# A change to a kernel

A Trainium2 kernel in Tile for eight cores. Each change is traced through the code before it is run; then its result is given, and at the end why.

## The inputs

From the reference program:

~~~python
kernel_name = 'mk_early_fusion_d1_tok_img2048_r4_1f2298'
~~~

The reference program's inputs, by name, type and shape, before any split over the cores:

~~~text
x: bfloat16 [8, 256, 64, 2]
txt: bfloat16 [8, 128, 512]
L0_tok_log_dt: bfloat16 [256]
L0_tok_log_w_real: bfloat16 [256, 64]
L0_tok_w_imag: bfloat16 [256, 64]
L0_attn_W_to_kv: bfloat16 [128, 512]
L0_attn_W_compress: bfloat16 [64, 128]
L0_attn_ln_gamma: bfloat16 [64]
L0_attn_ln_beta: bfloat16 [64]
L0_attn_W_q_comp: bfloat16 [64, 64]
L0_attn_W_kv_comp: bfloat16 [128, 64]
L0_attn_W_comp2lat: bfloat16 [128, 64]
L0_attn_W_out_res: bfloat16 [512, 128]
L0_attn_b_out_res: bfloat16 [512]
L0_ffn_gate_weight: bfloat16 [8, 512]
L0_ffn_gate_w: bfloat16 [8, 352, 512]
L0_ffn_up_w: bfloat16 [8, 352, 512]
L0_ffn_down_w: bfloat16 [8, 512, 352]
L0_ffn_sh_gate_w: bfloat16 [704, 512]
L0_ffn_sh_up_w: bfloat16 [704, 512]
L0_ffn_sh_down_w: bfloat16 [512, 704]
~~~

## The kernel

This version passes the check below. Parts that the changes do not touch are left out, as marked.

~~~python
import math
import ml_dtypes
import numpy as np
from concourse import mybir
BF = mybir.dt.bfloat16
F32 = mybir.dt.float32
AF = mybir.ActivationFunctionType
ALU = mybir.AluOpType
AX = mybir.AxisListType
GROUPS = [list(range(8))]
ALL = ("core_a", "core_b", "hbm")
T = 384
TOK = 256
HS = 32
D = 512
F = 352
FS = 704
NE = 8
MAGIC = 12582912.0
def input_shard_spec():
    return {
        "x": (None, ALL, None, None),
# ... lines 23 to 33 left out
def _bf(a):
    return np.ascontiguousarray(np.asarray(a, np.float32)).astype(ml_dtypes.bfloat16)
# ... lines 36 to 77 left out
CB = {}
# ... lines 79 to 82 left out
CBW = _o
def kernel(tc, ins, outs):
# ... lines 85 to 87 left out
    C = {k: nc.inline_tensor(v, name="cst_" + k) for k, v in _consts().items()}
    LNEXP = "natural_log_exp_and_others"
    with tc.sbuf_pool(name="sb", bufs=1) as sb, tc.psum_pool(name="ps", bufs=8) as pp:
        sa_cm = tc.tile_pool(name="sa", bufs=1)
        sa = sa_cm.__enter__()
        def st(shape, dt, name):
            return sb.tile(shape, dt, name=name)
        def sx(shape, dt, name, tag=None):
            return sa.tile(shape, dt, name=name, tag=tag or name)
        def ps(name, dt=F32, cols=None):
            cols = cols or (512 if dt == F32 else 1024)
            return pp.tile([128, cols], dt, name=name, tag="ps")
        act.preload_act_table_set(LNEXP)
# ... lines 101 to 107 left out
        A = sx([98, 128], BF, "A")
# ... lines 109 to 111 left out
        sp.dma_start(out=identf[:], in_=C["identf"][:, :])
        ident = st([128, 128], BF, "ident")
        sp.dma_start(out=ident[:], in_=C["ident"][:, :])
        xs = sx([128, 2, 64, 2], BF, "xs")
        xf = ins["x"][:, :, :, :].rearrange("(t c) h n r -> t (c h) (n r)", t=2)
# ... lines 117 to 121 left out
        su_n = sx([88, 512], BF, "su_n")
        dn_n = sx([64, NE, F], BF, "dn_n")
        sd_n = sx([64, FS], BF, "sd_n")
        pool.dma_start(out=sg_n[:], in_=ins["L0_ffn_sh_gate_w"][:, :])
        pool.dma_start(out=su_n[:], in_=ins["L0_ffn_sh_up_w"][:, :])
        for t, nm in ((wg_n, "L0_ffn_gate_w"), (wu_n, "L0_ffn_up_w")):
            pool.dma_start(out=t[:, 0:2, :], in_=ins[nm][0, 0:256, :].rearrange("(a p) d -> p a d", p=128))
            pool.dma_start(out=t[0:96, 2, :], in_=ins[nm][0, 256:352, :])
        pool.dma_start(out=dn_n[:], in_=ins["L0_ffn_down_w"][:, :, :].rearrange("e h f -> h e f"))
        pool.dma_start(out=sd_n[:], in_=ins["L0_ffn_sh_down_w"][:, :])
        wkv = sx([128, 512], BF, "wkv")
        sp.dma_start(out=wkv[:], in_=ins["L0_attn_W_to_kv"][:, :])
        wcp = sx([64, 128], BF, "wcp")
        sp.dma_start(out=wcp[:], in_=ins["L0_attn_W_compress"][:, :])
        cbt = st([128, CBW], BF, "cbt")
        sp.dma_start(out=cbt[:], in_=C["cb"][:, :])
        K_ = {n: cbt[:, a:b] for n, (a, b) in CB.items()}
        txn = sx([128, 512], BF, "txn")
        sp.dma_start(out=txn[:], in_=ins["txt"][0, :, :])
        wq = sx([64, 64], BF, "wq")
        sp.dma_start(out=wq[:], in_=ins["L0_attn_W_q_comp"][:, :])
        wkvc = sx([128, 64], BF, "wkvc")
        sp.dma_start(out=wkvc[:], in_=ins["L0_attn_W_kv_comp"][:, :])
        gb = sx([128, 2, 64], BF, "gb")
        for j, nm in enumerate(("L0_attn_ln_gamma", "L0_attn_ln_beta")):
            sp.dma_start(out=gb[:, j], in_=ins[nm][:].unsqueeze(0).to_broadcast([128, 64]))
        wc2 = sx([128, 64], BF, "wc2")
        sp.dma_start(out=wc2[:], in_=ins["L0_attn_W_comp2lat"][:, :])
        wor = sx([128, 4, 128], BF, "wor")
        sp.dma_start(out=wor[:], in_=ins["L0_attn_W_out_res"][:, :].rearrange("(a p) f -> p a f", p=128))
        wo = st([65, 512], BF, "wo")
        sp.dma_start(out=wo[64:65, :], in_=ins["L0_attn_b_out_res"][:].rearrange("(p f) -> p f", p=1))
        b4 = sx([128, 4], BF, "b4")
        sp.dma_start(out=b4[:], in_=ins["L0_attn_b_out_res"][:].rearrange("(p f) -> p f", f=4))
        gw_n = sx([8, 512], BF, "gw_n")
        sp.dma_start(out=gw_n[:], in_=ins["L0_ffn_gate_weight"][:, :])
        with tc.manual_schedule(engines={mybir.EngineType.PE, mybir.EngineType.Activation, mybir.EngineType.DVE, mybir.EngineType.Pool}):
# ... lines 159 to 162 left out
            dtp = sx([32, 1], F32, "dtp")
            dve.tensor_scalar(out=dtp[:], in0=dt_[:], scalar1=1.0 / (2 * math.pi), scalar2=None, op0=ALU.mult)
            def dup(ap, n=32):
                return ap.unsqueeze(2).to_broadcast([n, 64, 2])
            def dd(ap):
                return ap.rearrange("p (n r) -> p n r", r=2)
            S_ = sx([64, 128], BF, "S_")
# ... lines 170 to 172 left out
            dve.tensor_copy(out=sh_[:], in_=sg[:])
            act.copy(out=dd(S_[0:32, :]), in_=dup(sh_[:]))
            dve.tensor_tensor(out=dd(S_[32:64, :]), in0=dup(sg[:]), in1=dup(sh_[:]), op=ALU.subtract)
            ph = sx([32, 64], F32, "ph")
            hi = sx([32, 64], BF, "hi")
            r1 = sx([32, 64], F32, "r1")
            mid = sx([32, 64], BF, "mid")
            dve.tensor_scalar(out=ph[:], in0=wim[:], scalar1=dtp[:, 0:1], scalar2=None, op0=ALU.mult)
            dve.tensor_copy(out=hi[:], in_=ph[:])
            act.copy(out=dd(A[0:32, :]), in_=dup(hi[:]))
            dve.tensor_tensor(out=r1[:], in0=ph[:], in1=hi[:], op=ALU.subtract)
            dve.tensor_copy(out=mid[:], in_=r1[:])
            act.copy(out=dd(A[32:64, :]), in_=dup(mid[:]))
            dve.tensor_tensor(out=dd(A[64:96, :]), in0=dup(r1[:]), in1=dup(mid[:]), op=ALU.subtract)
            sga, sgk = ps("sga"), ps("sgk")
            pe.matmul(sga[:, 0:512], lhsT=S_[:], rhs=kx[0:64, 0, 0:512], start=True, stop=True)
            pe.matmul(sgk[:, 0:288], lhsT=S_[:], rhs=kx[0:64, 0, 512:800], start=True, stop=True)
            xa = [ps("xa0"), ps("xa1")]
            xk = [ps("xk0"), ps("xk1")]
            for j in range(2):
                pe.matmul(xa[j][:, 0:512], lhsT=A[:], rhs=kx[:, j, 0:512], start=True, stop=True)
            for j in range(2):
                pe.matmul(xk[j][:, 0:288], lhsT=A[:], rhs=kx[:, j, 512:800], start=True, stop=True)
            mg = sx([128, 24, HS], BF, "mg")
            mgo = sx([128, HS], F32, "mgo")
            mgf = mg[:].rearrange("p l h -> p (l h)")
            act.activation(out=mgf[:, 0:512], in_=sga[:, 0:512], func=AF.Exp, scale=-1.0)
            act.activation(out=mgf[:, 512:768], in_=sgk[:, 0:256], func=AF.Exp, scale=-1.0)
            act.activation(out=mgo[:], in_=sgk[:, 256:288], func=AF.Exp, scale=-1.0)
            w2 = sx([32, 2, 64], F32, "w2")
            nat = sx([32, 2, 64, 2], F32, "nat")
            dve.tensor_tensor(out=w2[:, 0], in0=wr[0:32], in1=wr[0:32], op=ALU.mult)
            dve.tensor_tensor(out=w2[:, 1], in0=wim[0:32], in1=wim[0:32], op=ALU.mult)
            dve.tensor_tensor(out=w2[:, 0], in0=w2[:, 0], in1=w2[:, 1], op=ALU.add)
            dve.reciprocal(out=w2[:, 1], in_=w2[:, 0])
            Rr = sx([128, 2, 800], F32, "Rr", "rg")
            t2 = sx([128, 2, 800], F32, "t2")
            act.activation(out=Rr[:, 1, 0:512], in_=xa[1][:, 0:512], func=AF.Copy, bias=MAGIC)
            act.activation(out=Rr[:, 1, 512:800], in_=xk[1][:, 0:288], func=AF.Copy, bias=MAGIC)
            act.preload_act_table(AF.Sin)
            for (x, a, b) in ((xa, 0, 512), (xk, 512, 800)):
                dve.tensor_scalar(out=Rr[:, 0, a:b], in0=x[0][:, 0:b - a], scalar1=MAGIC, scalar2=None, op0=ALU.add)
                for j in range(2):
                    dve.scalar_tensor_tensor(out=t2[:, j, a:b], in0=Rr[:, j, a:b], scalar=MAGIC, in1=x[j][:, 0:b - a],
                                             op0=ALU.subtract, op1=ALU.subtract)
            SGU = st([128, 8, 768], BF, "SGU")
            pool.memset(SGU[:, :, FS:768], 0.0)
            SGUv = SGU[:, :, 0:FS].rearrange("p k (r f) -> p k r f", r=NE)
            GT = st([128, 4, NE, F], BF, "GT")
            UT = st([128, 4, NE, F], BF, "UT")
            DT = st([128, 8, 28, 64], BF, "DT")
            o512 = st([128, 128], BF, "o512")
            pool.memset(o512[:], 1.0 / 512)
            sq64 = st([128, 64], BF, "sq64")
            pool.memset(sq64[0:64, :], 1.0 / 64)
            pool.memset(sq64[64:128, :], -1.0 / 64)
            mneg = st([128, 128], BF, "mneg")
            pool.memset(mneg[0:64, :], 0.0)
            pool.memset(mneg[64:128, :], -1.0 / 64)
            SE = math.sqrt(1e-5)
            scv = st([128, 1], F32, "scv")
# ... lines 234 to 238 left out
            vv = st([128, 3, 128], BF, "vv")
            oT = st([65, T], BF, "oT")
            ch = st([65, T], BF, "ch")
            wccA = st([128, 4, 128], BF, "wccA")
# ... lines 243 to 250 left out
            for t in range(2):
                for r in range(2):
                    pool.tensor_scalar(out=xd[:, t, r], in0=xs[:, t, :, r].unsqueeze(2).to_broadcast([128, 64, 2]),
                                       scalar1=2.0, scalar2=None, op0=ALU.mult)
            s_ = sx([128, 2, 24, HS], BF, "s_", "stu")
            so = sx([128, 2, HS], F32, "so")
            sf = s_[:].rearrange("p j l h -> p j (l h)")
            SC = -2 * math.pi
            for j in range(2):
                act.activation(out=sf[:, j, 0:512], in_=t2[:, j, 0:512], func=AF.Sin, scale=SC)
            act.activation(out=so[:], in_=t2[:, :, 768:800], func=AF.Sin, scale=SC)
            last_sin = act.activation(out=sf[:, :, 512:768], in_=t2[:, :, 512:768], func=AF.Sin, scale=SC)
            sgu_o = sx([128, 8, 88], BF, "sgu_o")
            wps = ps("wps", BF)
            for j, src in enumerate((sg_n, su_n)):
                for k in range(4):
                    o = 88 * (4 * j + k)
                    pe.transpose(wps[:, o:o + 88], src[:, 128 * k:128 * k + 128], ident[0:88, 0:88])
            gt_o = st([128, 4, F], BF, "gt_o")
            ut_o = st([128, 4, F], BF, "ut_o")
            wpg = []
            for src in (wg_n, wu_n):
                for kk in range(2):
                    wp = ps("wp", BF)
                    wpg.append(wp)
                    for k2 in range(2):
                        k = 2 * kk + k2
                        for a, n in ((0, 128), (1, 128), (2, 96)):
                            pe.transpose(wp[:, F * k2 + 128 * a:F * k2 + 128 * a + n],
                                         src[0:n, a, 128 * k:128 * k + 128], ident[0:n, 0:n])
            def gu_out(dst, q):
                act.copy(out=dst[:, 2 * (q % 2):2 * (q % 2) + 2, :], in_=wpg[q][:, 0:2 * F].rearrange("p (k f) -> p k f", k=2))
            dnf = dn_n[:].rearrange("p e f -> p (e f)")
            def dt_mm(j0, j1, wp=None, base=None):
                wp = wp or ps("wpd", BF)
                base = j0 if base is None else base
                for j in range(j0, j1):
                    n = 64 if j == 27 else 128
                    s__ = dnf[:, 128 * j:128 * j + 128] if j < 22 else sd_n[:, 128 * (j - 22):128 * (j - 22) + n]
                    pe.transpose(wp[0:n, 64 * (j - base):64 * (j - base) + 64], s__, ident[0:64, 0:64])
                return wp
            def dt_out(wp, base, j0, j1, cp=None):
                cp = cp or act.copy
                je = min(j1, 27)
                cp(out=dt_o[:, j0:je, :].rearrange("p a b -> p (a b)"), in_=wp[:, 64 * (j0 - base):64 * (je - base)])
                if j1 == 28:
                    cp(out=dt_o[0:64, 27, :], in_=wp[0:64, 64 * (27 - base):64 * (28 - base)])
# ... lines 298 to 347 left out
            e2b = sx([128, 8, 8, HS], BF, "e2b", "eg")
            def outer(e, dst, j, a0, a1):
                n = a1 - a0
                e.tensor_tensor(out=dst[:, a0:a1], in0=tg[:, j, a0:a1].unsqueeze(2).to_broadcast([128, n, 8, HS]),
                                in1=tg[:, j, 8:16].unsqueeze(1).to_broadcast([128, n, 8, HS]), op=ALU.mult)
# ... lines 353 to 355 left out
            with tc.collective(replica_groups=GROUPS, shared_outs=[SGUv, GT[:, 0:2]], sems=2, stream="w0") as cc:
                for i, (o_, i_) in enumerate(((SGUv, sgu_o[:]), (GT[:, 0:2], gt_o[:, 0:2]))):
                    inc = cc.remote_dma_broadcast_einops(o_, i_, remote_sem=cc.sems[i], repeat="R p k f -> S p k R f")
                    cc.wait_inc(cc.sems[i], inc, acquire=[o_])
            outer(dve, e2a, 0, PE2, 8)
            outer(dve, e2b, 1, PE2, 8)
# ... lines 362 to 380 left out
            g2 = sx([128, 8, 8, HS], BF, "g2", "eg")
            def gprod(e, dst, j, k0, k1, h0, h1):
                n = k1 - k0
                sh = [128, n, 8, h1 - h0]
                e.tensor_tensor(out=dst[:, k0:k1, :, h0:h1], in0=cb[:, j, :, h0:h1].unsqueeze(1).to_broadcast(sh),
                                in1=uv[:, j, k0:k1, h0:h1].unsqueeze(2).to_broadcast(sh), op=ALU.mult)
            snd = sx([128, 8, 4, HS], BF, "snd")
            e2f = e2a[:].rearrange("p a b h -> p (a b) h")
            def g_half(hh):
                h0, h1 = 16 * hh, 16 * hh + 16
                gprod(pool, g2, 1, 0, PA, h0, h1)
                gprod(dve, g1, 0, 0, 8, h0, h1)
                gprod(dve, g2, 1, PA, 8, h0, h1)
                pool.tensor_tensor(out=g1[:, 0:PA, :, h0:h1], in0=g1[:, 0:PA, :, h0:h1], in1=g2[:, 0:PA, :, h0:h1], op=ALU.subtract)
                dve.tensor_tensor(out=g1[:, PA:8, :, h0:h1], in0=g1[:, PA:8, :, h0:h1], in1=g2[:, PA:8, :, h0:h1], op=ALU.subtract)
            kps = []
            def kp_half(hh):
                pair = [ps("kp%da" % hh), ps("kp%db" % hh)]
                kps.extend(pair)
                for h in range(8):
                    for q in range(2):
                        hg = 16 * hh + 8 * q + h
                        pe.matmul(pair[q][64 * q:64 * q + 64, 64 * h:64 * h + 64], lhsT=e2f[:, :, hg], rhs=g1[:, :, :, hg], start=True, stop=True)
            def snd_q(q, cp):
                o = 64 * (q % 2)
                src = kps[q][o:o + 64, :].rearrange("p (h k s c) -> p s c k h", h=8, k=4, s=2)
                for s in range(2):
                    cp(out=snd[64 * s:64 * s + 64, :, :, 8 * q:8 * q + 8], in_=src[:, s])
            qk = st([128, 3, T], BF, "qk")
            mt = st([128, T], BF, "mt")
            def hpart(k, lo, n):
                if lo >= TOK:
                    return hx[:, k, lo - TOK:lo - TOK + n]
                return rcv[:, lo // HS:(lo + n) // HS, k, :]
            def norm_qkv(lo):
                n = 128
                sl_ = slice(lo, lo + n)
# ... lines 418 to 460 left out
            def adv(g, n):
                for _ in range(n):
                    next(g)
# ... lines 464 to 489 left out
            for j, (n, g) in enumerate(((64, wqg), (128, wkg))):
                dve.tensor_reduce(out=wjs[0:n, j:j + 1], in_=wj[0:n, j], axis=AX.X, op=ALU.add)
            kp_half(1)
            snd_q(2, dve.tensor_copy)
            snd_q(3, act.copy)
            for j, (n, g) in enumerate(((64, wqg), (128, wkg))):
                dve.tensor_copy(out=g[:, 64:65], in_=wjs[0:n, j:j + 1])
# ... lines 497 to 504 left out
            with tc.collective(replica_groups=GROUPS, shared_outs=[GT[:, 2:4], UT[:]], sems=2, stream="w1") as cc:
                for i, (o_, i_) in enumerate(((GT[:, 2:4], gt_o[:, 2:4]), (UT[:], ut_o[:]))):
                    inc = cc.remote_dma_broadcast_einops(o_, i_, remote_sem=cc.sems[i], repeat="R p k f -> S p k R f")
                    cc.wait_inc(cc.sems[i], inc, acquire=[o_])
            wop = ps("wop")
            pe.matmul(wop[0:64, :], lhsT=wc2[:], rhs=wsum[:], start=True, stop=True)
            qkvp = ps("qkvp")
            pe.matmul(qkvp[0:65, 0:128], lhsT=wqg[:], rhs=K_["rq"][0:64], start=True, stop=True)
            pe.matmul(qkvp[0:65, 128:448], lhsT=wkg[:], rhs=K_["rk"], start=True, stop=True)
            pe.matmul(qkvp[0:64, 448:449], lhsT=wc2[:], rhs=wsb[:], start=True, stop=True)
            for f in range(4):
                pe.matmul(qkvp[:, 450:451], lhsT=o512[:], rhs=b4[:, f:f + 1], start=(f == 0), stop=(f == 3))
            wqkv = st([65, 448], BF, "wqkv")
            act.copy(out=wqkv[:], in_=qkvp[0:65, 0:448])
            act.copy(out=wo[0:64, :], in_=wop[0:64, :])
            next(tx)
            gwp = ps("gwp", BF)
            for k in range(4):
                pe.transpose(gwp[:, 8 * k:8 * k + 8], gw_n[:, 128 * k:128 * k + 128], ident[0:8, 0:8])
            gwT = st([128, 4, 8], BF, "gwT")
            wom = sx([65, 1], F32, "wom")
            woc = st([65, 512], BF, "woc")
            dve.tensor_scalar(out=wom[0:64], in0=qkvp[0:64, 448:449], scalar1=-1.0 / D, scalar2=None, op0=ALU.mult)
            dve.tensor_scalar(out=wom[64:65], in0=qkvp[64:65, 450:451], scalar1=-1.0, scalar2=None, op0=ALU.mult)
            hs = st([128, 4, TOK], BF, "hs")
            for k in range(4):
                pool.tensor_copy(out=hs[:, k].rearrange("p (r h) -> p r h", r=8), in_=rcv[:, :, k, :])
            mx = st([128, 3], BF, "mx")
            def softmax_mm(i, s__):
                n = 128 * (i + 1)
                qi = qk[:, 0, 128 * i:n]
                pe.matmul(s__, lhsT=qi, rhs=qk[:, 1, 0:n], start=True, stop=False)
                pe.matmul(s__, lhsT=qi, rhs=qk[:, 2, 0:n], start=False, stop=False)
                pe.matmul(s__[:, n - 128:n], lhsT=ident[:], rhs=K_["mask"], start=False, stop=True)
            def softmax_rd(i, s__):
                dve.tensor_reduce(out=mx[:, i:i + 1], in_=s__, axis=AX.X, op=ALU.max)
            def softmax_mx(i, s__):
                softmax_mm(i, s__)
                softmax_rd(i, s__)
            def scores_t(j, t0, dst, first):
                for r in (1, 2):
                    pe.matmul(dst, lhsT=qk[:, r, 128 * j:128 * j + 128], rhs=qk[:, 0, t0:T if t0 else 128], start=(r == 1 and first), stop=False)
                if 128 * j >= t0:
                    o = 128 * j - t0
                    pe.matmul(dst[:, o:o + 128] if t0 == 0 else dst[:, 0:128], lhsT=K_["mask"], rhs=ident[:], start=False, stop=False)
            def minus_mx(i, dst, last):
                pe.matmul(dst, lhsT=mx[:, i:i + 1].to_broadcast([128, 128]), rhs=K_["nident"], start=False, stop=last)
            lns = st([128, 128], F32, "lns")
            rin = st([64, T], F32, "rin")
            adv(n0, 2)
            next(n1)
            dve.tensor_scalar(out=woc[:], in0=wo[:], scalar1=wom[:, 0:1], scalar2=None, op0=ALU.add)
            dt_out(wpd1, 14, 14, 28, dve.tensor_copy)
            next(n0)
# ... lines 559 to 563 left out
            next(tx)
            act.copy(out=gwT[:].rearrange("p a b -> p (a b)"), in_=gwp[:, 0:32])
            adv(n0, 2)
            dt_out(wpd0, 0, 0, 14, dve.tensor_copy)
# ... lines 568 to 575 left out
            sT0 = ps("sT0")
            scores_t(0, 0, sT0[:, 0:128], True)
            next(n1)
            hc0 = [ps("hc0a"), ps("hc0b")]
            for k in range(4):
                pe.matmul(hc0[k // 2][:, 128 * (k % 2):128 * (k % 2) + 128], lhsT=ident[:], rhs=hpart(k, 0, 128), start=(k % 2 == 0), stop=False)
            minus_mx(0, sT0[:, 0:128], True)
            next(n1)
            pT0 = st([128, 128], BF, "pT0")
            act.activation(out=pT0[:], in_=sT0[:, 0:128], func=AF.Exp, scale=0.125)
            ov0 = ps("ov0")
            pe.matmul(ov0[:, 0:128], lhsT=vv[:, 0, :], rhs=pT0[:], start=True, stop=True)
            for k in range(4):
                pe.matmul(hc0[k // 2][:, 128 * (k % 2):128 * (k % 2) + 128], lhsT=mneg[:], rhs=mt[:, 0:128], start=False, stop=False)
            spare = ps("spare")
            def warm(n):
                for _ in range(n):
                    pe.matmul(spare[:, 0:128], lhsT=ident[:], rhs=ident[:], start=True, stop=True)
            warm(4)
            next(n1)
            act.activation(out=lns[64:128, 0:128], in_=ov0[64:128, 0:128], func=AF.Ln)
            act.activation(out=rin[:, 0:128], in_=lns[64:128, 0:128], func=AF.Exp, scale=-1.0)
            dve.tensor_tensor(out=oT[0:64, 0:128], in0=ov0[0:64, 0:128], in1=rin[:, 0:128], op=ALU.mult)
            next(n1)
            for k in range(4):
                pe.matmul(hc0[k // 2][:, 128 * (k % 2):128 * (k % 2) + 128], lhsT=woc[:, 128 * k:128 * k + 128], rhs=oT[:, 0:128], start=False, stop=(k % 2 == 1))
            h20 = st([128, 512], BF, "h20")
            hq0 = st([128, 512], BF, "hq0")
            for j in range(2):
                act.activation(out=hq0[:, 256 * j:256 * j + 256], in_=hc0[j][:, 0:256], func=AF.Square)
            for j in range(2):
                dve.tensor_copy(out=h20[:, 256 * j:256 * j + 256], in_=hc0[j][:, 0:256])
            s12 = [ps("s1"), ps("s2")]
            softmax_mx(1, s12[0][:, 0:256])
            warm(3)
            vq0 = ps("vq0")
            for k in range(4):
                pe.matmul(vq0[:, 0:128], lhsT=o512[:], rhs=hq0[:, 128 * k:128 * k + 128], start=(k == 0), stop=(k == 3))
            v20 = st([128, 128], F32, "v20")
            rs0 = st([128, 128], BF, "rs0")
            act.activation(out=v20[:], in_=vq0[:, 0:128], func=AF.Ln, bias=e10[:, 1:2])
            act.activation(out=rs0[:], in_=v20[:], func=AF.Exp, scale=-0.5)
            softmax_mm(2, s12[1][:, 0:384])
            act.preload_act_table_set("exp_and_others")
            x20 = st([128, 4, 128], BF, "x20")
            dve.tensor_tensor(out=x20[:], in0=h20[:].rearrange("p (k t) -> p k t", k=4), in1=rs0[:].unsqueeze(1).to_broadcast([128, 4, 128]), op=ALU.mult)
            softmax_rd(2, s12[1][:, 0:384])
            sTa, sTb = ps("sTa"), ps("sTb")
            scores_t(0, 128, sTa[:, 0:256], True)
            scores_t(1, 128, sTa[:, 256:512], False)
            for r in (1, 2):
                pe.matmul(sTb[:, 0:128], lhsT=qk[:, r, 256:384], rhs=qk[:, 0, 256:384], start=(r == 1), stop=False)
            pe.matmul(sTb[:, 0:128], lhsT=K_["mask"], rhs=ident[:], start=False, stop=False)
            sa_cm.__exit__(None, None, None)
            lb_cm = tc.tile_pool(name="lb", bufs=1, reuse_waits="tile")
            lb = lb_cm.__enter__()
            fw_cm = tc.tile_pool(name="fw", bufs=3)
            fw = fw_cm.__enter__()
            wbb = lb.tile([128, NE, T], BF, name="wbb")
            at = lb.tile([128, 28, T], BF, name="at")
            N1 = TOK
            def router(i0, m, x):
                r = range(m)
# ... lines 639 to 649 left out
                sh = [128, m, 8]
                dve.tensor_tensor(out=le[:], in0=lg[:], in1=m8[:, :, 0:1].to_broadcast(sh), op=ALU.subtract)
                act.activation(out=le[:], in_=le[:], func=AF.Exp)
                ls = st([128, m], F32, "ls" + nm)
                dve.tensor_reduce(out=ls[:], in_=le[:], axis=AX.X, op=ALU.add)
                dve.reciprocal(out=ls[:], in_=ls[:])
                mk = st([128, m, 8], F32, "mk" + nm)
                dve.tensor_tensor(out=mk[:], in0=lg[:], in1=m8[:, :, 1:2].to_broadcast(sh), op=ALU.is_ge)
                dve.tensor_tensor(out=mk[:], in0=mk[:], in1=le[:], op=ALU.mult)
                wm = st([128, m, 8], BF, "wm" + nm)
                dve.tensor_tensor(out=wm[:], in0=mk[:], in1=ls[:].unsqueeze(2).to_broadcast(sh), op=ALU.mult)
                yield
                wtp2 = ps("wtp2", BF)
                for i in r:
                    pe.transpose(wtp2[0:8, 128 * i:128 * i + 128], wm[:, i, :], ident[:])
                wT = st([8, 128 * m], BF, "wT" + nm)
                dve.tensor_copy(out=wT[:], in_=wtp2[0:8, 0:128 * m])
                wdr = nc.dram_tensor("wdr" + nm, [8, 128 * m], BF)
                sp.dma_start(out=wdr[:, :], in_=wT[:])
                sp.dma_start(out=wbb[:, :, 128 * i0:128 * (i0 + m)], in_=wdr[:, :].unsqueeze(0).to_broadcast([128, NE, 128 * m]))
                yield
            h21 = st([128, 4, N1], BF, "h21")
            hq1 = st([128, 4, N1], BF, "hq1")
            hcs = []
            def hc_pre(kk):
                hc = ps("hc")
                hcs.append(hc)
                for k2 in range(2):
                    k = 2 * kk + k2
                    o_ = hc[:, 256 * k2:256 * k2 + 256]
                    pe.matmul(o_[:, 0:128], lhsT=ident[:], rhs=hpart(k, 128, 128), start=(k2 == 0), stop=False)
                    pe.matmul(o_[:, 128:256], lhsT=ident[:], rhs=hpart(k, 256, 128), start=False, stop=False)
                    pe.matmul(o_, lhsT=mneg[:], rhs=mt[:, 128:T], start=False, stop=False)
            def hc_post(kk):
                for k2 in range(2):
                    k = 2 * kk + k2
                    pe.matmul(hcs[kk][:, 256 * k2:256 * k2 + 256], lhsT=woc[:, 128 * k:128 * k + 128], rhs=oT[:, 128:T], start=False, stop=(k2 == 1))
            def hc_out(kk):
                dve.tensor_copy(out=h21[:, 2 * kk:2 * kk + 2, :], in_=hcs[kk][:].rearrange("p (k t) -> p k t", k=2))
                act.activation(out=hq1[:, 2 * kk:2 * kk + 2, :], in_=hcs[kk][:].rearrange("p (k t) -> p k t", k=2), func=AF.Square)
            gtf = GT[:].rearrange("p k r f -> p k (r f)")
            utf = UT[:].rearrange("p k r f -> p k (r f)")
            order = list(range(22, 28)) + list(range(14, 22)) + list(range(14))
            def wts(jb, k, up):
                if jb >= 22:
                    return SGU[:, (4 if up else 0) + k, 128 * (jb - 22):128 * (jb - 22) + 128]
                return (utf if up else gtf)[:, k, 128 * jb:128 * jb + 128]
            def gate_up(bank, jbs, x):
                for up in range(2):
                    for q, jb in enumerate(jbs):
                        o = 256 * up + 128 * q
                        for k in range(4):
                            pe.matmul(bank[:, o:o + 128], lhsT=wts(jb, k, up), rhs=x[:, k, :], start=(k == 0), stop=(k == 3))
            def scale_w(e, jb, t0, t1):
                e0, e1 = 128 * jb // F, (128 * jb + 127) // F
                cut = F * e1 - 128 * jb if e1 > e0 else 128
                for a, b, x in {128: [(0, 128, e0)], 96: [(0, 96, e0), (96, 128, e1)], 64: [(0, 64, e0), (64, 128, e1)],
                                32: [(0, 32, e0), (32, 64, e1), (64, 128, e1)]}[cut]:
                    e.tensor_tensor(out=at[a:b, jb, t0:t1], in0=at[a:b, jb, t0:t1], in1=wbb[a:b, x, t0:t1], op=ALU.mult)
            fo = lb.tile([128, 3, 512], BF, name="fo")
            fin = lb.tile([128, 3, 8, 512], BF, name="fin")
            def unit(i, u, x):
                jbs = order[2 * u:2 * u + 2]
                gu = ps("gu")
                gate_up(gu, jbs, x)
                dst = at[:, jbs[0]:jbs[0] + 2, 128 * i:128 * i + 128]
                up_ = gu[:, 256:512].rearrange("p (j t) -> p j t", j=2)
                sl = fw.tile([128, 256], BF, name="sl")
                if i == 0:
                    act.activation(out=sl[:], in_=gu[:, 0:256], func=AF.Tanh, scale=0.5)
                    sg_ = fw.tile([128, 256], BF, name="sg_")
                    dve.scalar_tensor_tensor(out=sg_[:], in0=sl[:], scalar=1.0, in1=gu[:, 0:256], op0=ALU.add, op1=ALU.mult)
                    dve.scalar_tensor_tensor(out=dst, in0=sg_[:].rearrange("p (j t) -> p j t", j=2), scalar=0.5, in1=up_, op0=ALU.mult, op1=ALU.mult)
                else:
                    act.activation(out=sl[:], in_=gu[:, 0:256], func=AF.Silu)
                    dve.tensor_tensor(out=dst, in0=up_, in1=sl[:].rearrange("p (j t) -> p j t", j=2), op=ALU.mult)
            def scale_unit(e, i, u):
                jb = order[2 * u]
                if jb >= 22:
                    return
                e0, e1 = 128 * jb // F, (128 * jb + 255) // F
                if e0 == e1:
                    sl_ = slice(128 * i, 128 * i + 128)
                    e.tensor_tensor(out=at[:, jb:jb + 2, sl_], in0=at[:, jb:jb + 2, sl_],
                                    in1=wbb[:, e0, sl_].unsqueeze(1).to_broadcast([128, 2, 128]), op=ALU.mult)
                else:
                    for j in (jb, jb + 1):
                        scale_w(e, j, 128 * i, 128 * i + 128)
            def down(pi, i, a, b):
                y = ps("y")
                yv = y[:, 0:b - a].rearrange("p (r h) -> p r h", h=64)
                tk = slice(128 * i, 128 * i + 128)
                for k in range(a // 128, b // 128):
                    pe.matmul(y[:, 128 * k - a:128 * k - a + 128], lhsT=hx[:, k, :] if i == 2 else hs[:, k, tk], rhs=ident[:], start=(k == a // 128), stop=False)
                pe.matmul(y[:, 0:b - a], lhsT=oT[:, tk], rhs=wo[:, a:b], start=False, stop=False)
                for idx, jb in enumerate(order):
                    if idx in (14, 24):
                        yield
                    n = 64 if jb == 27 else 128
                    pe.matmul(yv, lhsT=at[0:n, jb, tk], rhs=DT[0:n, a // 64:b // 64, jb, :], start=False, stop=(idx == 27))
                (act.copy if pi in (0, 2) else dve.tensor_copy)(out=fo[:, i, a:b], in_=y[:, 0:b - a])
                with tc.collective(replica_groups=GROUPS, shared_outs=[fin[:, i, :, a:b]], sems=1, stream="o%d" % pi) as cc:
                    inc = cc.remote_dma_broadcast_einops(fin[:, i, :, a:b], fo[:, i, a:b], remote_sem=cc.sems[0], repeat="R p f -> S p R f")
                    cc.wait_inc(cc.sems[0], inc, acquire=[fin[:, i, :, a:b]])
                sp.dma_start(out=out[:, tk, a:b].rearrange("r p d -> p r d"), in_=fin[:, i, :, a:b])
            r0 = router(0, 1, x20)
            next(r0)
            for j in range(2):
                minus_mx(1, sTa[:, 256 * j:256 * j + 128], False)
            for j in range(2):
                minus_mx(2, sTa[:, 256 * j + 128:256 * j + 256], j == 1)
            minus_mx(2, sTb[:, 0:128], True)
            unit(0, 0, x20)
            pTa = st([128, 512], BF, "pTa")
            pTb = st([128, 128], BF, "pTb")
            act.activation(out=pTa[:], in_=sTa[:], func=AF.Exp, scale=0.125)
            act.activation(out=pTb[:], in_=sTb[:, 0:128], func=AF.Exp, scale=0.125)
            unit(0, 1, x20)
            ov = ps("ov")
            for j in range(2):
                pe.matmul(ov[:, 0:256], lhsT=vv[:, j, :], rhs=pTa[:, 256 * j:256 * j + 256], start=(j == 0), stop=False)
            pe.matmul(ov[:, 128:256], lhsT=vv[:, 2, :], rhs=pTb[:], start=False, stop=True)
            hc_pre(0)
            hc_pre(1)
            next(r0)
            unit(0, 2, x20)
            dve.reciprocal(out=rin[:, 128:T], in_=ov[64:128, 0:256])
            dve.tensor_tensor(out=oT[0:64, 128:T], in0=ov[0:64, 0:256], in1=rin[:, 128:T], op=ALU.mult)
            unit(0, 3, x20)
            unit(0, 4, x20)
            unit(0, 5, x20)
            unit(0, 6, x20)
            hc_post(0)
            hc_post(1)
            scale_unit(pool, 0, 3)
            with tc.collective(replica_groups=GROUPS, shared_outs=[DT[:, :, 0:14]], sems=1, stream="w2") as cc:
                inc = cc.remote_dma_broadcast_einops(DT[:, :, 0:14].rearrange("p r j h -> p r (j h)"), dt_o[:, 0:14].rearrange("p j h -> p (j h)"),
                                                     remote_sem=cc.sems[0], repeat="R p f -> S p R f")
                cc.wait_inc(cc.sems[0], inc, acquire=[DT[:, :, 0:14]])
            hc_out(0)
            hc_out(1)
            unit(0, 7, x20)
            unit(0, 8, x20)
            unit(0, 9, x20)
            vq1 = ps("vq1")
            for k in range(4):
                pe.matmul(vq1[:, 0:N1], lhsT=o512[:], rhs=hq1[:, k, :], start=(k == 0), stop=(k == 3))
            vq1s = st([128, N1], F32, "vq1s")
            dve.tensor_copy(out=vq1s[:], in_=vq1[:, 0:N1])
            v21 = st([128, N1], F32, "v21")
            rs1 = st([128, N1], BF, "rs1")
            x21 = st([128, 4, N1], BF, "x21")
            for u in range(10, 14):
                unit(0, u, x20)
                scale_unit(pool if u % 2 == 0 else dve, 0, u - 6)
            for u in range(8, 14):
                scale_unit(pool if u % 2 == 0 else dve, 0, u)
            act.preload_act_table_set(LNEXP)
            act.activation(out=v21[:], in_=vq1s[:], func=AF.Ln, bias=e10[:, 1:2])
            act.activation(out=rs1[:], in_=v21[:], func=AF.Exp, scale=-0.5)
            dve.tensor_tensor(out=x21[:], in0=h21[:], in1=rs1[:].unsqueeze(1).to_broadcast([128, 4, N1]), op=ALU.mult)
            d0 = down(0, 0, 0, 512)
            next(d0)
            r1_ = router(1, 2, x21)
            next(r1_)
            act.preload_act_table(AF.Silu)
            next(d0)
            next(r1_)
            for _ in d0:
                pass
            for i in (1, 2):
                x = x21[:, :, 128 * i - 128:128 * i]
                for u in range(14):
                    unit(i, u, x)
                    if u >= 1:
                        scale_unit(dve, i, u - 1)
                scale_unit(dve, i, 13)
                for pc in ([(1, 1, 0, 512)] if i == 1 else [(2, 2, 0, 256), (3, 2, 256, 512)]):
                    for _ in down(*pc):
                        pass
        fw_cm.__exit__(None, None, None)
        lb_cm.__exit__(None, None, None)
~~~

## The check

Each version is built for the chip and then run in the instruction-level simulator with its race detector on. The run must end, and the outputs must be finite and agree with the reference within bounds. A version can fail by a data race, a semaphore race, a deadlock, NaN or inf, wrong values, a read of memory that it has not written, or a refusal by the build. The simulator fills memory that was never written with NaN and refuses most reads of bytes that still belong to an earlier tile. Tile gives a tile its slot at its first write; tiles of one tag take their slots in the order in which the code first writes them, while other ready work may be reordered; a deadlock over slots is found when the kernel is built. The race detector takes semaphore waits and drains, with what follows from them, as order. Queue order serves between TensorE's matmuls and transposes, except in the row-tile case below; on another engine it does not order a compute instruction's write after an earlier compute instruction's read, whatever the distance. It also counts as data races, when nothing orders them, two engines on one PSUM bank and 32-partition quadrant, reads included; two matmuls from different row tiles of one tiling mode into one bank and quadrant; and two Pool instructions in which different Q7 cores both read or both write the same 16 partitions, the cores being counted from each operand's start partition. A wait on an engine's compute instruction covers its earlier compute instructions. Most reads of SBUF or PSUM bytes last written under another tensor's name are refused, padding included.

## Change 1, to the kernel above

~~~diff
--- before.py
+++ after.py
@@ -136,7 +136,7 @@
         cbt = st([128, CBW], BF, "cbt")
         sp.dma_start(out=cbt[:], in_=C["cb"][:, :])
         K_ = {n: cbt[:, a:b] for n, (a, b) in CB.items()}
-        txn = sx([128, 512], BF, "txn")
+        txn = st([128, 512], BF, "txn")
         sp.dma_start(out=txn[:], in_=ins["txt"][0, :, :])
         wq = sx([64, 64], BF, "wq")
         sp.dma_start(out=wq[:], in_=ins["L0_attn_W_q_comp"][:, :])
@@ -591,7 +591,9 @@
             def warm(n):
                 for _ in range(n):
                     pe.matmul(spare[:, 0:128], lhsT=ident[:], rhs=ident[:], start=True, stop=True)
-            warm(4)
+            mbp = ps("mbp")
+            pe.matmul(mbp[:, 0:256], lhsT=mneg[:], rhs=mt[:, 128:T], start=True, stop=True)
+            warm(2)
             next(n1)
             act.activation(out=lns[64:128, 0:128], in_=ov0[64:128, 0:128], func=AF.Ln)
             act.activation(out=rin[:, 0:128], in_=lns[64:128, 0:128], func=AF.Exp, scale=-1.0)
@@ -599,6 +601,11 @@
             next(n1)
             for k in range(4):
                 pe.matmul(hc0[k // 2][:, 128 * (k % 2):128 * (k % 2) + 128], lhsT=woc[:, 128 * k:128 * k + 128], rhs=oT[:, 0:128], start=False, stop=(k % 2 == 1))
+            mb = st([128, 256], BF, "mb")
+            act.copy(out=mb[:], in_=mbp[:, 0:256])
+            h21 = st([128, 4, 256], BF, "h21")
+            pool.tensor_tensor(out=h21[:, :, 0:128], in0=hs[:, :, 128:256], in1=mb[:, 0:128].unsqueeze(1).to_broadcast([128, 4, 128]), op=ALU.add)
+            pool.tensor_tensor(out=h21[:, :, 128:256], in0=hx[:], in1=mb[:, 128:256].unsqueeze(1).to_broadcast([128, 4, 128]), op=ALU.add)
             h20 = st([128, 512], BF, "h20")
             hq0 = st([128, 512], BF, "hq0")
             for j in range(2):
@@ -668,28 +675,22 @@
                 sp.dma_start(out=wdr[:, :], in_=wT[:])
                 sp.dma_start(out=wbb[:, :, 128 * i0:128 * (i0 + m)], in_=wdr[:, :].unsqueeze(0).to_broadcast([128, NE, 128 * m]))
                 yield
-            h21 = st([128, 4, N1], BF, "h21")
             hq1 = st([128, 4, N1], BF, "hq1")
             hcs = []
-            def hc_pre(kk):
-                hc = ps("hc")
-                hcs.append(hc)
+            def hc_post(kk):
+                hcs.append(ps("hc"))
                 for k2 in range(2):
                     k = 2 * kk + k2
-                    o_ = hc[:, 256 * k2:256 * k2 + 256]
-                    pe.matmul(o_[:, 0:128], lhsT=ident[:], rhs=hpart(k, 128, 128), start=(k2 == 0), stop=False)
-                    pe.matmul(o_[:, 128:256], lhsT=ident[:], rhs=hpart(k, 256, 128), start=False, stop=False)
-                    pe.matmul(o_, lhsT=mneg[:], rhs=mt[:, 128:T], start=False, stop=False)
-            def hc_post(kk):
-                for k2 in range(2):
-                    k = 2 * kk + k2
-                    pe.matmul(hcs[kk][:, 256 * k2:256 * k2 + 256], lhsT=woc[:, 128 * k:128 * k + 128], rhs=oT[:, 128:T], start=False, stop=(k2 == 1))
+                    pe.matmul(hcs[kk][:, 256 * k2:256 * k2 + 256], lhsT=woc[:, 128 * k:128 * k + 128], rhs=oT[:, 128:T], start=True, stop=True)
             def hc_out(kk):
-                dve.tensor_copy(out=h21[:, 2 * kk:2 * kk + 2, :], in_=hcs[kk][:].rearrange("p (k t) -> p k t", k=2))
-                act.activation(out=hq1[:, 2 * kk:2 * kk + 2, :], in_=hcs[kk][:].rearrange("p (k t) -> p k t", k=2), func=AF.Square)
+                hk = h21[:, 2 * kk:2 * kk + 2, :]
+                dve.tensor_tensor(out=hk, in0=hcs[kk][:].rearrange("p (k t) -> p k t", k=2), in1=hk, op=ALU.add)
+                act.activation(out=hq1[:, 2 * kk:2 * kk + 2, :], in_=hk, func=AF.Square)
+                pool.tensor_tensor(out=hq1[:, 2 * kk], in0=hq1[:, 2 * kk], in1=hq1[:, 2 * kk + 1], op=ALU.add)
             gtf = GT[:].rearrange("p k r f -> p k (r f)")
             utf = UT[:].rearrange("p k r f -> p k (r f)")
             order = list(range(22, 28)) + list(range(14, 22)) + list(range(14))
+            SGU2 = SGU[:].rearrange("p (u k) f -> p u k f", u=2)
             def wts(jb, k, up):
                 if jb >= 22:
                     return SGU[:, (4 if up else 0) + k, 128 * (jb - 22):128 * (jb - 22) + 128]
@@ -697,6 +698,11 @@
             def gate_up(bank, jbs, x):
                 for up in range(2):
                     for q, jb in enumerate(jbs):
+                        if jb == 27:
+                            for k in range(4):
+                                if not up:
+                                    pe.matmul(bank[:, 128:256], lhsT=SGU2[:, :, k, 640:704], rhs=x[:, k, :], start=(k == 0), stop=(k == 3))
+                            continue
                         o = 256 * up + 128 * q
                         for k in range(4):
                             pe.matmul(bank[:, o:o + 128], lhsT=wts(jb, k, up), rhs=x[:, k, :], start=(k == 0), stop=(k == 3))
@@ -715,14 +721,32 @@
                 dst = at[:, jbs[0]:jbs[0] + 2, 128 * i:128 * i + 128]
                 up_ = gu[:, 256:512].rearrange("p (j t) -> p j t", j=2)
                 sl = fw.tile([128, 256], BF, name="sl")
+                half = jbs[1] == 27
+                n = 128 if half else 256
+                if half:
+                    dst = dst[:, 0:1]
+                    up_ = up_[:, 0:1]
+                lo, hi = slice(0, 64), slice(64, 128)
+                d27 = at[0:64, 27, 128 * i:128 * i + 128]
+                slv = sl[:, 0:n].rearrange("p (j t) -> p j t", t=128)
                 if i == 0:
-                    act.activation(out=sl[:], in_=gu[:, 0:256], func=AF.Tanh, scale=0.5)
                     sg_ = fw.tile([128, 256], BF, name="sg_")
-                    dve.scalar_tensor_tensor(out=sg_[:], in0=sl[:], scalar=1.0, in1=gu[:, 0:256], op0=ALU.add, op1=ALU.mult)
-                    dve.scalar_tensor_tensor(out=dst, in0=sg_[:].rearrange("p (j t) -> p j t", j=2), scalar=0.5, in1=up_, op0=ALU.mult, op1=ALU.mult)
+                    act.activation(out=sl[:, 0:n], in_=gu[:, 0:n], func=AF.Tanh, scale=0.5)
+                    if half:
+                        act.activation(out=sl[lo, 128:256], in_=gu[lo, 128:256], func=AF.Tanh, scale=0.5)
+                    dve.scalar_tensor_tensor(out=sg_[:, 0:n], in0=sl[:, 0:n], scalar=1.0, in1=gu[:, 0:n], op0=ALU.add, op1=ALU.mult)
+                    if half:
+                        dve.scalar_tensor_tensor(out=sg_[hi, 128:256], in0=sl[lo, 128:256], scalar=1.0, in1=gu[lo, 128:256], op0=ALU.add, op1=ALU.mult)
+                    dve.scalar_tensor_tensor(out=dst, in0=sg_[:, 0:n].rearrange("p (j t) -> p j t", t=128), scalar=0.5, in1=up_, op0=ALU.mult, op1=ALU.mult)
+                    if half:
+                        dve.scalar_tensor_tensor(out=d27, in0=sg_[hi, 128:256], scalar=0.5, in1=gu[hi, 128:256], op0=ALU.mult, op1=ALU.mult)
                 else:
-                    act.activation(out=sl[:], in_=gu[:, 0:256], func=AF.Silu)
-                    dve.tensor_tensor(out=dst, in0=up_, in1=sl[:].rearrange("p (j t) -> p j t", j=2), op=ALU.mult)
+                    act.activation(out=sl[:, 0:n], in_=gu[:, 0:n], func=AF.Silu)
+                    if half:
+                        act.activation(out=sl[hi, 128:256], in_=gu[lo, 128:256], func=AF.Silu)
+                    dve.tensor_tensor(out=dst, in0=up_, in1=slv, op=ALU.mult)
+                    if half:
+                        dve.tensor_tensor(out=d27, in0=gu[hi, 128:256], in1=sl[hi, 128:256], op=ALU.mult)
             def scale_unit(e, i, u):
                 jb = order[2 * u]
                 if jb >= 22:
@@ -739,15 +763,19 @@
                 y = ps("y")
                 yv = y[:, 0:b - a].rearrange("p (r h) -> p r h", h=64)
                 tk = slice(128 * i, 128 * i + 128)
-                for k in range(a // 128, b // 128):
-                    pe.matmul(y[:, 128 * k - a:128 * k - a + 128], lhsT=hx[:, k, :] if i == 2 else hs[:, k, tk], rhs=ident[:], start=(k == a // 128), stop=False)
-                pe.matmul(y[:, 0:b - a], lhsT=oT[:, tk], rhs=wo[:, a:b], start=False, stop=False)
+                if i < 2:
+                    for k in range(a // 128, b // 128):
+                        pe.matmul(y[:, 128 * k - a:128 * k - a + 128], lhsT=hs[:, k, tk], rhs=ident[:], start=(k == a // 128), stop=False)
+                pe.matmul(y[:, 0:b - a], lhsT=oT[:, tk], rhs=wo[:, a:b], start=(i == 2), stop=False)
                 for idx, jb in enumerate(order):
                     if idx in (14, 24):
                         yield
                     n = 64 if jb == 27 else 128
                     pe.matmul(yv, lhsT=at[0:n, jb, tk], rhs=DT[0:n, a // 64:b // 64, jb, :], start=False, stop=(idx == 27))
-                (act.copy if pi in (0, 2) else dve.tensor_copy)(out=fo[:, i, a:b], in_=y[:, 0:b - a])
+                if i == 2:
+                    dve.tensor_tensor(out=fo[:, i, a:b], in0=y[:, 0:b - a], in1=txn[:, a:b], op=ALU.add)
+                else:
+                    (act.copy if i == 0 else dve.tensor_copy)(out=fo[:, i, a:b], in_=y[:, 0:b - a])
                 with tc.collective(replica_groups=GROUPS, shared_outs=[fin[:, i, :, a:b]], sems=1, stream="o%d" % pi) as cc:
                     inc = cc.remote_dma_broadcast_einops(fin[:, i, :, a:b], fo[:, i, a:b], remote_sem=cc.sems[0], repeat="R p f -> S p R f")
                     cc.wait_inc(cc.sems[0], inc, acquire=[fin[:, i, :, a:b]])
@@ -769,8 +797,6 @@
             for j in range(2):
                 pe.matmul(ov[:, 0:256], lhsT=vv[:, j, :], rhs=pTa[:, 256 * j:256 * j + 256], start=(j == 0), stop=False)
             pe.matmul(ov[:, 128:256], lhsT=vv[:, 2, :], rhs=pTb[:], start=False, stop=True)
-            hc_pre(0)
-            hc_pre(1)
             next(r0)
             unit(0, 2, x20)
             dve.reciprocal(out=rin[:, 128:T], in_=ov[64:128, 0:256])
@@ -792,8 +818,8 @@
             unit(0, 8, x20)
             unit(0, 9, x20)
             vq1 = ps("vq1")
-            for k in range(4):
-                pe.matmul(vq1[:, 0:N1], lhsT=o512[:], rhs=hq1[:, k, :], start=(k == 0), stop=(k == 3))
+            for kk in range(2):
+                pe.matmul(vq1[:, 0:N1], lhsT=o512[:], rhs=hq1[:, 2 * kk, :], start=(kk == 0), stop=(kk == 1))
             vq1s = st([128, N1], F32, "vq1s")
             dve.tensor_copy(out=vq1s[:], in_=vq1[:, 0:N1])
             v21 = st([128, N1], F32, "v21")
@@ -824,7 +850,7 @@
                     if u >= 1:
                         scale_unit(dve, i, u - 1)
                 scale_unit(dve, i, 13)
-                for pc in ([(1, 1, 0, 512)] if i == 1 else [(2, 2, 0, 256), (3, 2, 256, 512)]):
+                for pc in ([(1, 1, 0, 512)] if i == 1 else [(2, 2, 0, 256), (3, 2, 256, 384), (4, 2, 384, 512)]):
                     for _ in down(*pc):
                         pass
         fw_cm.__exit__(None, None, None)
~~~

### Trace

1. Hunks in order.
 - `txn` moves from pool `sa` to `sb` (1024 B per partition).
 - A PSUM tile `mbp` (tag `ps`) takes a matmul of `mneg` and `mt[:, 128:T]`; `warm(4)` becomes `warm(2)`.
 - `mb` (512 B) is added. `h21` moves up and Pool fills it from `hs`, `hx` and `mb`.
 - `hc_pre` goes. `hc_post` writes fresh `hc` tiles. `hc_out` adds into `h21`, squares it, and Pool sums pairs of `hq1`.
 - `SGU2` is a view of `SGU`. `gate_up` packs block 27's gate and up into one 128-row output.
 - `unit` handles that packed block by partition halves.
 - `down` for i=2 takes its residual from `txn` on DVE.
 - `vq1` uses two matmuls. The last output splits into pieces (3, 256:384) and (4, 384:512).

2. `txn` lifetime. The new read `in1=txn[:, a:b]` comes after `sa_cm.__exit__`. Would it read bytes of a closed pool? No: `txn = st(...)` places it in `sb`, which stays open to the end. The writer is the printed load of all 128 rows and 512 columns. Shapes are [128,256], [128,128] and [128,128] for the three pieces. Operands are one PSUM and one SBUF input on DVE, within the limit of one PSUM input. Space grows by at most 1024 + 512 B; the total cannot be formed from the printed lines.

3. Is `txn` the same residual as the removed matmul on `hx[:, k, :]`? That matmul produced `hx[:, k, :]` transposed, which is [token, feature]. `hpart` treats `hx` as tokens 256 to 383, and `txn` holds `txt[0]`, 128 tokens by 512 features. The build of `hx` is left out; the printed shapes and its role fit a plain transpose.

4. `mbp` reads `mt[:, 128:T]` earlier than `hc_pre` did. Are those columns written by then? For columns 256:384, every printed `next(tx)` precedes this point and nothing from the `sT0` line to the `sa` exit resumes `tx`; `softmax_mm(2, ...)` and later uses need no more of it. For columns 128:256, generator `n1` still has two resumes after `mbp`. The write inside `norm_qkv` is left out, so the printed lines do not settle which step makes it. `mt` appears with `mneg` as a mean term, and a norm needs its mean before its scaling, so an early step is the natural place.

5. PSUM slots. Tag `ps` has 8 slots, and `mbp` is first written before `spare`. Around it live `hc0a`, `hc0b`, `ov0`, `spare`, and whatever `n1` holds; `sT0` is released by the `pT0` Exp. Does freeing `mbp` depend on something queued behind it? Its only reader is `act.copy(out=mb[:], ...)`, waiting on PE's `mbp` matmul alone, placed after the `rin` Exp and the `n1` activations. With first writes in order `sT0, hc0a, hc0b, ov0, mbp, spare, s1, vq0, s2`, the ninth reuses a slot whose readers are the `pT0` Exp, the `hc0` square and copy, all free of later tiles. Unseen `n1` tiles could add one or two, yet their readers come earlier on the queues. Later pressure drops, since `hc` is no longer held from unit 2 to unit 7.

6. `h21` on Pool. `hs[:, :, 128:256]` is [128,4,128]. Its writer puts `rcv[:, :, k, :]` at r*32+h, so columns 128:256 equal `rcv[:, 4:8, k, :]`, which is `hpart(k, 128, 128)`. `hx[:]` must be [128,4,128], as `hpart` indexes it for tokens 256 to 383. All inputs lie in SBUF, so Pool's lack of PSUM access is respected. All operands start at partition 0, so each Q7 core stays on its own 16 partitions. `mb` comes from Act; Tile supplies that wait.

7. `hc_post`. Two `start=True, stop=True` matmuls write columns 0:256 and 256:512 of one bank. Does the second erase the first? The Trainium skill's PSUM page states that the first-matmul flag clears bits, not data, so the first half stays. The sum `woc` part + `h21` equals the old accumulation of identity, mean and `woc`, with extra bf16 roundings of `mb` and of the partial sum. `hq1[:, 0] + hq1[:, 1]` and `hq1[:, 2] + hq1[:, 3]` are then summed by two matmuls, the same four terms.

8. Packed block 27. `order` pairs are (22,23), (24,25), (26,27), so only u=2 has `jbs[1] == 27`. `SGU2[:, :, k, 640:704]` is [128,2,64]: u=0 gate, u=1 up, since `SGU` rows 0 to 3 are gate and 4 to 7 up. Output partitions 0 to 63 are gate, 64 to 127 up, at columns 128:256. Bank writes: gate 26 at 0:128, packed at 128:256, up 26 at 256:384; 384:512 is unwritten. Each accumulation group ends before the next starts, so bit clearing loses nothing. Is 384:512 read? `up_[:, 0:1]` is 256:384 only, so no. The stationary operand steps partitions only in dim 0, with two element dims after it.

9. `unit(0, 2)`. Tanh covers `sl[:, 0:128]` and `sl[0:64, 128:256]`. DVE writes `sg_[64:128, 128:256]` from `sl` and `gu` on 0:64; then `at[0:64, 27, ...]` from `sg_` and `gu` on 64:128. Inputs of each instruction share a start partition, and the outputs shift by 64. Formula: 0.5*(tanh+1)*gate*up, correct. For i=1 and 2, Silu writes `sl[64:128]` from `gu[0:64]`, and DVE multiplies it by `gu[64:128]`. Nothing reads the unset halves of `sl` or `sg_`.

10. Bank conflict: the second Tanh reads `gu` on Act while DVE's first operation, which needs only the first Tanh, reads the same bank. Is the pair ordered? Tile orders accesses by two engines to one bank of one tensor, reads included, so DVE waits for both Tanh instructions.

11. `at[64:128, 27, :]` is now never written. `scale_unit` returns for jb >= 22, and `down` uses `n = 64` for jb 27. No reader remains.

12. `down`, i=2. `start=(i == 2)` on the `oT` matmul covers all of `y[:, 0:b - a]` before accumulation. For (4, 384, 512), `yv` is [128,2,64] and `DT[..., 6:8, jb, :]` matches. Stream "o4" opens its own collective with one semaphore; `fin` and `out` slices 256:384 and 384:512 are disjoint. For i=0 and 1 the residual path is unchanged.

13. Weighing. No certain fault was traced. The riskiest new access is the early read `rhs=mt[:, 128:T]`; columns 256:384 are closed by the last `next(tx)` preceding it, while 128:256 rest on the left-out `norm_qkv`. Less likely are a slot cycle or a router choice shifted by extra rounding. The forecast is a pass.

Verdict before the run: it passes the check (chance of passing: 79 in 100).

### Result

The version was refused by the build.

~~~text
AssertionError: matmul: the stationary operand (lhsT) lowers to [[6144, 128], [3072, 2], [1, 64]], which must be a [K, M] pattern with exactly one free dimension (got 3 dims including the partition dim); slice or rearrange lhsT so its free dims merge (the compiler back end: "RHS AP can only have one free dimension")
~~~

## Trying a fix

The message refuses a stationary operand that lowers to [[6144, 128], [3072, 2], [1, 64]]. `SGU` has 8 * 768 = 6144 elements per partition. In `SGU2[:, :, k, 640:704]`, `u` steps 4 * 768 = 3072 elements with count 2, and the last dim counts 64. A step of 3072 cannot merge with a run of 64, so two free dims remain where one is allowed. The added `lhsT=SGU2[...]` in `gate_up` sets this off. A repair can put gate and up columns side by side. `SGU[:, k, 704:768]` adjoins the gate columns and holds only the memset's padding, which only block 27 used; copying `SGU[:, 4 + k, 640:704]` there needs no space and keeps four matmuls. The other printed `lhsT` operands have one free dim.

~~~diff
--- before.py
+++ after.py
@@ -691,5 +691,5 @@
             utf = UT[:].rearrange("p k r f -> p k (r f)")
             order = list(range(22, 28)) + list(range(14, 22)) + list(range(14))
-            SGU2 = SGU[:].rearrange("p (u k) f -> p u k f", u=2)
+            pool.tensor_copy(out=SGU[:, 0:4, FS:768], in_=SGU[:, 4:8, 640:FS])
             def wts(jb, k, up):
                 if jb >= 22:
@@ -702,5 +702,5 @@
                             for k in range(4):
                                 if not up:
-                                    pe.matmul(bank[:, 128:256], lhsT=SGU2[:, :, k, 640:704], rhs=x[:, k, :], start=(k == 0), stop=(k == 3))
+                                    pe.matmul(bank[:, 128:256], lhsT=SGU[:, k, 640:768], rhs=x[:, k, :], start=(k == 0), stop=(k == 3))
                             continue
                         o = 256 * up + 128 * q
~~~

`SGU[:, k, 640:768]` is one free run of 128, gate in output rows 0 to 63 and up in 64 to 127. The Pool copy reads `SGUv` after the `w0` acquire, writes outside it, and Tile makes PE wait for it. It starts at partition 0 and adds no bytes. Pool now waits there for `w0`, whose sends come earlier. The build stopped before the early `mt[:, 128:T]` read, the space total and slots could be judged, so those remain the main risks. Chance of passing: 70 in 100.

The patched version passed the check.

The pass confirms the one-free-dim operand, and that no fault checked for lay behind the refusal, the early `mt` read and the slots included. It was a simulator run, not one on a chip. The patch cures the fault and keeps the packing; it gives up the zero padding in `SGU[:, 0:4, 704:768]` and makes Pool wait for `w0` at the copy. A separate [128, 4, 128] tile would serve too, at 1024 B per partition.

## Why change 1 failed

The deciding rule comes from the message: a stationary operand is a [K, M] pattern with exactly one free dimension. Before the change `wts` kept to it, since `SGU[:, (4 if up else 0) + k, ...]` fixes the middle index and leaves 128 elements at step 1. Block 27's gate and up columns then went through separate matmuls, so nothing had to join them in one operand.

On a chip. The build refuses this version, so no program exists and nothing reaches a chip.

The trace in hindsight. Step 8 went wrong. It found the right operand, [128,2,64], and closed with "The stationary operand steps partitions only in dim 0, with two element dims after it." It tested the partition rule and took two free dims as harmless for the stationary side without checking. The printed weights, such as `wts(jb, k, up)` or `woc[:, 128 * k:128 * k + 128]`, each have one free dim, which was a reason to look again.

Step 6 is loose: `rcv[:, 4:8, k, :]` is right for columns 128:256 (128/32 = 4), but the shape of `hx` was inferred from `hpart`. Step 7's count of bits and data holds. Step 4 leans on the usual order of a norm for `mt[:, 128:256]`; that proves nothing, though the patched version keeps the read there and passes.

To carry over. When a change packs two weight slices into one matmul (`perf_mode=DoubleRow` apart) through a strided view, write out the stationary operand's steps and counts: the free dims must merge into one. For two dims that each count more than one, this means that the outer step equals the inner step times the inner count. The one dim that remains may itself be strided, as in `e2f[:, :, hg]`.
